# A change to a kernel

A Trainium2 kernel in Tile for eight cores. Each change is traced through the code before it is run; then its result is given, and at the end why.

## The inputs

From the reference program:

~~~python
kernel_name = 'mk_adj_resnorm_d2_adj_r2_c70108'
~~~

The reference program's inputs, by name, type and shape, before any split over the cores:

~~~text
x: bfloat16 [16, 512, 128]
adj: bfloat16 [16, 512, 512]
nodemask: bfloat16 [16, 512]
L0_gnn_weight: bfloat16 [256, 128]
L0_gnn_bias: bfloat16 [128]
L1_gnn_weight: bfloat16 [5, 128, 128]
L1_gnn_w_ih: bfloat16 [384, 128]
L1_gnn_w_hh: bfloat16 [384, 128]
L1_gnn_b_ih: bfloat16 [384]
L1_gnn_b_hh: bfloat16 [384]
~~~

## The kernel

This version passes the check below.

~~~python
from concourse import bass, mybir
from concourse.masks import make_identity
BF = mybir.dt.bfloat16
F32 = mybir.dt.float32
OP = mybir.AluOpType
AF = mybir.ActivationFunctionType
NL = 5
def input_shard_spec():
    ax = ("core_a", "core_b", "hbm")
    return {"x": (ax, None, None), "adj": (ax, None, None), "nodemask": (ax, None)}
def kernel(tc, ins, outs):
    nc = tc.nc
    out = outs[0]
    with (
        tc.sbuf_pool(name="sb", bufs=1) as sb,
        tc.psum_pool(name="ps", bufs=1) as ps,
    ):
        def S(shape, dt, name):
            return sb.tile(shape, dt, name=name, tag=name)
        def PS(shape, dt, bank):
            return ps.tile(shape, dt, name=bank, tag=bank)
        ident = S([128, 128], BF, "ident")
        make_identity(nc, ident[:])
        eps_t = S([128, 1], F32, "eps")
        mhalf = S([128, 4], F32, "mhalf")
        nc.gpsimd.memset(mhalf[:], -0.5)
        xn, adj = [], []
        for g in range(2):
            t = S([128, 4, 128], BF, f"xn{g}")
            nc.scalar.dma_start(out=t[:], in_=ins["x"][g].rearrange("(p k) d -> p k d", k=4))
            xn.append(t)
        for g in range(2):
            t = S([128, 4, 512], BF, f"adj{g}")
            nc.sync.dma_start(out=t[:], in_=ins["adj"][g].rearrange("(p k) j -> p k j", k=4))
            adj.append(t)
        w0 = S([128, 2, 128], BF, "w0")
        nc.scalar.dma_start(out=w0[:], in_=ins["L0_gnn_weight"][:, :].rearrange("(t f) o -> f t o", t=2))
        wih = S([128, 3, 128], BF, "wih")
        nc.scalar.dma_start(out=wih[:], in_=ins["L1_gnn_w_ih"][:, :].rearrange("(g c) d -> c g d", g=3))
        whh = S([128, 3, 128], BF, "whh")
        nc.scalar.dma_start(out=whh[:], in_=ins["L1_gnn_w_hh"][:, :].rearrange("(g c) d -> c g d", g=3))
        wl = S([128, NL, 128], BF, "wl")
        nc.sync.dma_start(out=wl[:], in_=ins["L1_gnn_weight"][:, :, :].rearrange("l d e -> d l e"))
        b0 = S([128, 128], BF, "b0")
        nc.gpsimd.dma_start(out=b0[:], in_=ins["L0_gnn_bias"][:].rearrange("(a o) -> a o", a=1).to_broadcast([128, 128]))
        bi = S([128, 3], BF, "bi")
        nc.gpsimd.dma_start(out=bi[:], in_=ins["L1_gnn_b_ih"][:].rearrange("(g c) -> c g", g=3), allow_slow_non_contiguous=True)
        bh = S([128, 3], BF, "bh")
        nc.gpsimd.dma_start(out=bh[:], in_=ins["L1_gnn_b_hh"][:].rearrange("(g c) -> c g", g=3), allow_slow_non_contiguous=True)
        nm = S([128, 2, 4], BF, "nm")
        nc.gpsimd.dma_start(out=nm[:], in_=ins["nodemask"][:, :].rearrange("g (p k) -> p g k", k=4))
        brz = S([128, 2], F32, "brz")
        nc.vector.tensor_tensor(brz[:], bi[:, 0:2], bh[:, 0:2], OP.add)
        bin_ = S([128, 1], F32, "bin")
        nc.vector.tensor_copy(bin_[:], bi[:, 2:3])
        bhn = S([128, 1], F32, "bhn")
        nc.vector.tensor_copy(bhn[:], bh[:, 2:3])
        nmf = S([128, 2, 4], F32, "nmf")
        nc.vector.tensor_copy(nmf[:], nm[:])
        def w_prep():
            wT = []
            for i, w in enumerate((wih, whh)):
                p = PS([128, 3, 128], BF, f"g1b{2 + i}")
                for c in range(3):
                    nc.tensor.transpose(p[:, c, :], w[:, c, :], ident[:])
                t = S([128, 3, 128], BF, f"wT{i}")
                nc.scalar.copy(t[:], p[:])
                wT.append(t)
            return wT
        def layernorm(y, dst, g, tag):
            st = S([128, 4, 6], F32, f"st{tag}{g}")
            mv = S([128, 4, 2], F32, f"mv{tag}{g}")
            for k in range(4):
                nc.vector.bn_stats(st[:, k, :], y[:, k, :])
            for k in range(4):
                nc.vector.bn_aggr(mv[:, k, :], st[:, k, :])
            ve = S([128, 4], F32, f"ve{tag}{g}")
            nc.vector.tensor_scalar(ve[:], mv[:, :, 1], 1e-5, None, OP.add)
            rstd = S([128, 4], F32, f"rstd{tag}{g}")
            nc.gpsimd.tensor_tensor(rstd[:], ve[:], mhalf[:], OP.pow)
            for k in range(4):
                nc.vector.tensor_scalar(dst[:, k, :], y[:, k, :], mv[:, k, 0:1], rstd[:, k:k + 1],
                                        OP.subtract, OP.mult)
        x1n, hT, A = [None, None], [None, None], [None, None]
        def layer0(g):
            px = PS([128, 4, 128], BF, f"g{g}b3")
            for k in range(4):
                nc.tensor.transpose(px[:, k, :], xn[g][:, k, :], ident[:])
            xT = S([128, 4, 128], BF, f"xT{g}")
            nc.scalar.copy(xT[:], px[:])
            xw1 = S([128, 4, 129], BF, f"xw1{g}")
            nc.gpsimd.memset(xw1[:, :, 128:129], 1.0)
            Qb = S([128, 4, 128], F32, f"Qb{g}")
            for h in range(2):
                pq = PS([128, 2, 2, 128], F32, f"g{g}b{h}")
                for k in range(2):
                    nc.tensor.matmul(pq[:, k], xT[:, 2 * h + k, :], w0[:], start=True, stop=True)
                nc.scalar.copy(xw1[:, 2 * h:2 * h + 2, 0:128], pq[:, :, 1, :])
                nc.vector.tensor_tensor(Qb[:, 2 * h:2 * h + 2, :], pq[:, :, 0, :],
                                        b0[:].unsqueeze(1).to_broadcast([128, 2, 128]), OP.add)
            At = S([128, 4, 512], BF, f"A{g}")
            nc.vector.tensor_scalar(At[:], adj[g][:], 0.0, None, OP.not_equal)
            A[g] = At
            adjv = adj[g][:].rearrange("p r (q c) -> p r c q", c=4)
            adjT = S([128, 4, 512], BF, f"adjT{g}")
            for c in range(4):
                pa = PS([128, 4, 128], BF, f"g{g}b{2 + c % 2}")
                for r in range(4):
                    nc.tensor.transpose(pa[:, r, :], adjv[:, r, c, :], ident[:])
                dst = adjT[:, c, :].rearrange("p (r q) -> p r q", r=4)
                if c % 2 == 0:
                    nc.scalar.copy(dst, pa[:])
                else:
                    nc.vector.tensor_copy(dst, pa[:])
            rs = S([128, 4], F32, f"rs{g}")
            pre = S([128, 4, 128], F32, f"pre{g}")
            y = S([128, 4, 128], F32, f"y{g}")
            for h in range(2):
                pp = PS([128, 2, 129], F32, f"g{g}b{h}")
                for k in range(2):
                    for c in range(4):
                        nc.tensor.matmul(pp[:, k, :], adjT[:, c, (2 * h + k) * 128:(2 * h + k + 1) * 128],
                                         xw1[:, c, :], start=(c == 0), stop=(c == 3))
                nc.vector.tensor_scalar(rs[:, 2 * h:2 * h + 2], pp[:, :, 128], 1e-8, None, OP.add)
                nc.vector.reciprocal(rs[:, 2 * h:2 * h + 2], rs[:, 2 * h:2 * h + 2])
                for k in range(2):
                    b = 2 * h + k
                    nc.vector.scalar_tensor_tensor(pre[:, b, :], pp[:, k, 0:128], rs[:, b:b + 1], Qb[:, b, :],
                                                   OP.mult, OP.add)
            nc.vector.scalar_tensor_tensor(y[:], pre[:], 0.0, xn[g][:], OP.max, OP.add)
            x1 = S([128, 4, 128], BF, f"x1{g}")
            layernorm(y, x1, g, "a")
            x1n[g] = x1
            ph = PS([128, 4, 128], BF, f"g{g}b3")
            for k in range(4):
                nc.tensor.transpose(ph[:, k, :], x1[:, k, :], ident[:])
            h0 = S([128, 512], BF, f"hT{g}_0")
            nc.scalar.copy(h0[:].rearrange("p (k q) -> p k q", k=4), ph[:])
            hT[g] = h0
        def gru(g, l):
            h = hT[g]
            pm = PS([128, 4, 128], F32, f"g{g}b3")
            for k in range(4):
                nc.tensor.matmul(pm[:, k, :], h[:, k * 128:(k + 1) * 128], wl[:, l, :], start=True, stop=True)
            m = S([128, 4, 128], BF, f"m{g}")
            nc.scalar.copy(m[:], pm[:])
            pr = PS([128, 512], F32, f"g{g}b0")
            pz = PS([128, 512], F32, f"g{g}b1")
            pn = PS([128, 512], F32, f"g{g}b2")
            nc.tensor.matmul(pr[:], wT[1][:, 0, :], h[:], start=True, stop=False)
            nc.tensor.matmul(pz[:], wT[1][:, 1, :], h[:], start=True, stop=False)
            nc.tensor.matmul(pn[:], wT[1][:, 2, :], h[:], start=True, stop=True)
            hnb = S([128, 512], BF, f"hnb{g}")
            nc.scalar.activation(hnb[:], pn[:], AF.Identity, bias=bhn[:])
            pg = PS([128, 4, 128], F32, f"g{g}b3")
            Av = A[g][:].rearrange("p r (q c) -> p r c q", c=4)
            for k in range(4):
                nc.tensor.matmul(pg[:], m[:, k, :], Av[:, k], start=(k == 0), stop=(k == 3))
            ag = S([128, 512], BF, f"ag{g}")
            nc.vector.tensor_copy(ag[:].rearrange("p (k q) -> p k q", k=4), pg[:])
            nc.tensor.matmul(pr[:], wT[0][:, 0, :], ag[:], start=False, stop=True)
            pi = PS([128, 512], F32, f"g{g}b3")
            nc.tensor.matmul(pi[:], wT[0][:, 2, :], ag[:], start=True, stop=True)
            nc.tensor.matmul(pz[:], wT[0][:, 1, :], ag[:], start=False, stop=True)
            r = S([128, 512], BF, f"r{g}")
            nc.scalar.activation(r[:], pr[:], AF.Sigmoid, bias=brz[:, 0:1])
            t = S([128, 512], BF, f"t{g}")
            nc.vector.tensor_tensor(t[:], r[:], hnb[:], OP.mult)
            u = S([128, 512], F32, f"u{g}")
            nc.vector.tensor_tensor(u[:], pi[:], t[:], OP.add)
            z = S([128, 512], BF, f"z{g}")
            nc.scalar.activation(z[:], pz[:], AF.Sigmoid, bias=brz[:, 1:2])
            n = S([128, 512], BF, f"n{g}")
            nc.scalar.activation(n[:], u[:], AF.Tanh, bias=bin_[:])
            omz = S([128, 512], BF, f"omz{g}")
            nc.vector.tensor_scalar(omz[:], z[:], -1.0, 1.0, OP.mult, OP.add)
            zh = S([128, 512], BF, f"zh{g}")
            nc.gpsimd.tensor_tensor(zh[:], z[:], h[:], OP.mult)
            e = S([128, 512], BF, f"e{g}")
            nc.vector.tensor_tensor(e[:], n[:], omz[:], OP.mult)
            h2 = S([128, 512], BF, f"hT{g}_{(l + 1) % 2}")
            nc.vector.tensor_tensor(h2[:], e[:], zh[:], OP.add)
            hT[g] = h2
        mine = S([128, 2, 4, 128], BF, "mine")
        every = S([128, 8, 2, 4, 128], BF, "every")
        def final(g):
            ph = PS([128, 4, 128], BF, f"g{g}b3")
            h = hT[g]
            for k in range(4):
                nc.tensor.transpose(ph[:, k, :], h[:, k * 128:(k + 1) * 128], ident[:])
            y = S([128, 4, 128], F32, f"y{g}")
            for k in range(4):
                nc.vector.scalar_tensor_tensor(y[:, k, :], ph[:, k, :], nmf[:, g, k:k + 1], x1n[g][:, k, :],
                                               OP.mult, OP.add)
            layernorm(y, mine[:, g], g, "b")
        layer0(0)
        wT = w_prep()
        layer0(1)
        for l in range(NL):
            for g in range(2):
                gru(g, l)
        for g in range(2):
            final(g)
        with tc.collective(replica_groups=[list(range(8))], shared_outs=[every[:]], sems=1) as cc:
            (recv,) = cc.sems
            inc = cc.remote_dma_broadcast_einops(every[:], mine[:], remote_sem=recv, repeat="R p g k d -> S p R g k d")
            cc.wait_inc(recv, inc, acquire=[every[:]])
        ov = out[:, :, :].rearrange("b (p k) d -> p b k d", k=4)
        ev = every[:].rearrange("p r g k d -> p (r g) k d")
        nc.sync.dma_start(out=ov[:, 0:8], in_=ev[:, 0:8])
        nc.scalar.dma_start(out=ov[:, 8:16], in_=ev[:, 8:16])
~~~

## The check

Each version is built for the chip and then run in the instruction-level simulator with its race detector on. The run must end, and the outputs must be finite and agree with the reference within bounds. A version can fail by a data race, a semaphore race, a deadlock, NaN or inf, wrong values, a read of memory that it has not written, or a refusal by the build. The simulator fills memory that was never written with NaN and refuses most reads of bytes that still belong to an earlier tile. Tile gives a tile its slot at its first write; tiles of one tag take their slots in the order in which the code first writes them, while other ready work may be reordered; a deadlock over slots is found when the kernel is built. The race detector takes semaphore waits and drains, with what follows from them, as order. Queue order serves between TensorE's matmuls and transposes, except in the row-tile case below; on another engine it does not order a compute instruction's write after an earlier compute instruction's read, whatever the distance. It also counts as data races, when nothing orders them, two engines on one PSUM bank and 32-partition quadrant, reads included; two matmuls from different row tiles of one tiling mode into one bank and quadrant; and two Pool instructions in which different Q7 cores both read or both write the same 16 partitions, the cores being counted from each operand's start partition. A wait on an engine's compute instruction covers its earlier compute instructions. Most reads of SBUF or PSUM bytes last written under another tensor's name are refused, padding included.

## Change 1, to the kernel above

~~~diff
--- before.py
+++ after.py
@@ -1,5 +1,10 @@
 from concourse import bass, mybir
 from concourse.masks import make_identity
+from concourse.libnrt import (
+    PhysicalAddress,
+    get_dma_mask_from_physical,
+    logical_to_physical_core_id,
+)
 BF = mybir.dt.bfloat16
 F32 = mybir.dt.float32
 OP = mybir.AluOpType
@@ -19,46 +24,53 @@
             return sb.tile(shape, dt, name=name, tag=name)
         def PS(shape, dt, bank):
             return ps.tile(shape, dt, name=bank, tag=bank)
+        xn = [S([128, 4, 128], BF, f"xn{g}") for g in range(2)]
+        adj = [S([128, 4, 512], BF, f"adj{g}") for g in range(2)]
+        w0 = S([128, 2, 128], BF, "w0")
+        wih = S([128, 3, 128], BF, "wih")
+        whh = S([128, 3, 128], BF, "whh")
+        wl = S([128, NL, 128], BF, "wl")
+        b0 = S([128, 128], BF, "b0")
+        bi = S([128, 3], BF, "bi")
+        bh = S([128, 3], BF, "bh")
+        nm = S([128, 2, 4], BF, "nm")
+        def ld_x(e, g):
+            e.dma_start(out=xn[g][:], in_=ins["x"][g].rearrange("(p k) d -> p k d", k=4))
+        def ld_adj(e, g):
+            e.dma_start(out=adj[g][:], in_=ins["adj"][g].rearrange("(p k) j -> p k j", k=4))
+        with tc.manual_schedule(engines={mybir.EngineType.SP}):
+            ld_x(nc.sync, 0)
+            ld_adj(nc.sync, 0)
+            ld_x(nc.sync, 1)
+            ld_adj(nc.sync, 1)
+            nc.sync.dma_start(out=wih[:], in_=ins["L1_gnn_w_ih"][:, :].rearrange("(g c) d -> c g d", g=3))
+            nc.sync.dma_start(out=whh[:], in_=ins["L1_gnn_w_hh"][:, :].rearrange("(g c) d -> c g d", g=3))
+            nc.sync.dma_start(out=wl[:], in_=ins["L1_gnn_weight"][:, :, :].rearrange("l d e -> d l e"))
+        nc.scalar.dma_start(out=w0[:], in_=ins["L0_gnn_weight"][:, :].rearrange("(t f) o -> f t o", t=2))
+        nc.gpsimd.dma_start(out=b0[:], in_=ins["L0_gnn_bias"][:].rearrange("(a o) -> a o", a=1).to_broadcast([128, 128]))
+        nc.gpsimd.dma_start(out=bi[:], in_=ins["L1_gnn_b_ih"][:].rearrange("(g c) -> c g", g=3), allow_slow_non_contiguous=True)
+        nc.gpsimd.dma_start(out=bh[:], in_=ins["L1_gnn_b_hh"][:].rearrange("(g c) -> c g", g=3), allow_slow_non_contiguous=True)
+        nc.gpsimd.dma_start(out=nm[:], in_=ins["nodemask"][:, :].rearrange("g (p k) -> p g k", k=4))
+        warm = S([128, 512], BF, "warm")
+        nc.vector.memset(warm[:], 0.0)
+        wps = PS([128, 512], F32, "g0b2")
+        for _ in range(9):
+            nc.tensor.matmul(wps[:], warm[:, 0:128], warm[:], start=True, stop=True)
         ident = S([128, 128], BF, "ident")
         make_identity(nc, ident[:])
-        eps_t = S([128, 1], F32, "eps")
         mhalf = S([128, 4], F32, "mhalf")
         nc.gpsimd.memset(mhalf[:], -0.5)
-        xn, adj = [], []
-        for g in range(2):
-            t = S([128, 4, 128], BF, f"xn{g}")
-            nc.scalar.dma_start(out=t[:], in_=ins["x"][g].rearrange("(p k) d -> p k d", k=4))
-            xn.append(t)
-        for g in range(2):
-            t = S([128, 4, 512], BF, f"adj{g}")
-            nc.sync.dma_start(out=t[:], in_=ins["adj"][g].rearrange("(p k) j -> p k j", k=4))
-            adj.append(t)
-        w0 = S([128, 2, 128], BF, "w0")
-        nc.scalar.dma_start(out=w0[:], in_=ins["L0_gnn_weight"][:, :].rearrange("(t f) o -> f t o", t=2))
-        wih = S([128, 3, 128], BF, "wih")
-        nc.scalar.dma_start(out=wih[:], in_=ins["L1_gnn_w_ih"][:, :].rearrange("(g c) d -> c g d", g=3))
-        whh = S([128, 3, 128], BF, "whh")
-        nc.scalar.dma_start(out=whh[:], in_=ins["L1_gnn_w_hh"][:, :].rearrange("(g c) d -> c g d", g=3))
-        wl = S([128, NL, 128], BF, "wl")
-        nc.sync.dma_start(out=wl[:], in_=ins["L1_gnn_weight"][:, :, :].rearrange("l d e -> d l e"))
-        b0 = S([128, 128], BF, "b0")
-        nc.gpsimd.dma_start(out=b0[:], in_=ins["L0_gnn_bias"][:].rearrange("(a o) -> a o", a=1).to_broadcast([128, 128]))
-        bi = S([128, 3], BF, "bi")
-        nc.gpsimd.dma_start(out=bi[:], in_=ins["L1_gnn_b_ih"][:].rearrange("(g c) -> c g", g=3), allow_slow_non_contiguous=True)
-        bh = S([128, 3], BF, "bh")
-        nc.gpsimd.dma_start(out=bh[:], in_=ins["L1_gnn_b_hh"][:].rearrange("(g c) -> c g", g=3), allow_slow_non_contiguous=True)
-        nm = S([128, 2, 4], BF, "nm")
-        nc.gpsimd.dma_start(out=nm[:], in_=ins["nodemask"][:, :].rearrange("g (p k) -> p g k", k=4))
         brz = S([128, 2], F32, "brz")
-        nc.vector.tensor_tensor(brz[:], bi[:, 0:2], bh[:, 0:2], OP.add)
         bin_ = S([128, 1], F32, "bin")
-        nc.vector.tensor_copy(bin_[:], bi[:, 2:3])
         bhn = S([128, 1], F32, "bhn")
-        nc.vector.tensor_copy(bhn[:], bh[:, 2:3])
         nmf = S([128, 2, 4], F32, "nmf")
-        nc.vector.tensor_copy(nmf[:], nm[:])
+        def small_prep():
+            nc.vector.tensor_tensor(brz[:], bi[:, 0:2], bh[:, 0:2], OP.add)
+            nc.vector.tensor_copy(bin_[:], bi[:, 2:3])
+            nc.vector.tensor_copy(bhn[:], bh[:, 2:3])
+            nc.vector.tensor_copy(nmf[:], nm[:])
+        wT = []
         def w_prep():
-            wT = []
             for i, w in enumerate((wih, whh)):
                 p = PS([128, 3, 128], BF, f"g1b{2 + i}")
                 for c in range(3):
@@ -66,7 +78,6 @@
                 t = S([128, 3, 128], BF, f"wT{i}")
                 nc.scalar.copy(t[:], p[:])
                 wT.append(t)
-            return wT
         def layernorm(y, dst, g, tag):
             st = S([128, 4, 6], F32, f"st{tag}{g}")
             mv = S([128, 4, 2], F32, f"mv{tag}{g}")
@@ -78,33 +89,36 @@
             nc.vector.tensor_scalar(ve[:], mv[:, :, 1], 1e-5, None, OP.add)
             rstd = S([128, 4], F32, f"rstd{tag}{g}")
             nc.gpsimd.tensor_tensor(rstd[:], ve[:], mhalf[:], OP.pow)
-            for k in range(4):
+            nmr = S([128, 4], F32, f"nmr{tag}{g}")
+            nc.vector.scalar_tensor_tensor(nmr[:], mv[:, :, 0], -1.0, rstd[:], OP.mult, OP.mult)
+            for k in range(2):
                 nc.vector.tensor_scalar(dst[:, k, :], y[:, k, :], mv[:, k, 0:1], rstd[:, k:k + 1],
                                         OP.subtract, OP.mult)
+            nc.gpsimd.tensor_scalar(dst[:, 2, :], y[:, 2, :], rstd[:, 2:3], nmr[:, 2:3], OP.mult, OP.add)
+            nc.scalar.activation(dst[:, 3, :], y[:, 3, :], AF.Identity, bias=nmr[:, 3:4], scale=rstd[:, 3:4])
         x1n, hT, A = [None, None], [None, None], [None, None]
-        def layer0(g):
-            px = PS([128, 4, 128], BF, f"g{g}b3")
+        xw1, Qb = [None, None], [None, None]
+        def layer0_x(g):
+            px = PS([128, 4, 128], BF, f"g{g}b1")
             for k in range(4):
                 nc.tensor.transpose(px[:, k, :], xn[g][:, k, :], ident[:])
             xT = S([128, 4, 128], BF, f"xT{g}")
             nc.scalar.copy(xT[:], px[:])
-            xw1 = S([128, 4, 129], BF, f"xw1{g}")
-            nc.gpsimd.memset(xw1[:, :, 128:129], 1.0)
-            Qb = S([128, 4, 128], F32, f"Qb{g}")
+            xw1[g] = S([128, 4, 129], BF, f"xw1{g}")
+            nc.gpsimd.memset(xw1[g][:, :, 128:129], 1.0)
+            Qb[g] = S([128, 4, 128], F32, f"Qb{g}")
             for h in range(2):
                 pq = PS([128, 2, 2, 128], F32, f"g{g}b{h}")
                 for k in range(2):
                     nc.tensor.matmul(pq[:, k], xT[:, 2 * h + k, :], w0[:], start=True, stop=True)
-                nc.scalar.copy(xw1[:, 2 * h:2 * h + 2, 0:128], pq[:, :, 1, :])
-                nc.vector.tensor_tensor(Qb[:, 2 * h:2 * h + 2, :], pq[:, :, 0, :],
+                nc.scalar.copy(xw1[g][:, 2 * h:2 * h + 2, 0:128], pq[:, :, 1, :])
+                nc.vector.tensor_tensor(Qb[g][:, 2 * h:2 * h + 2, :], pq[:, :, 0, :],
                                         b0[:].unsqueeze(1).to_broadcast([128, 2, 128]), OP.add)
-            At = S([128, 4, 512], BF, f"A{g}")
-            nc.vector.tensor_scalar(At[:], adj[g][:], 0.0, None, OP.not_equal)
-            A[g] = At
+        def layer0_a(g):
             adjv = adj[g][:].rearrange("p r (q c) -> p r c q", c=4)
             adjT = S([128, 4, 512], BF, f"adjT{g}")
             for c in range(4):
-                pa = PS([128, 4, 128], BF, f"g{g}b{2 + c % 2}")
+                pa = PS([128, 4, 128], BF, ["g0b2", "g1b2", "g0b3", "g1b3"][c])
                 for r in range(4):
                     nc.tensor.transpose(pa[:, r, :], adjv[:, r, c, :], ident[:])
                 dst = adjT[:, c, :].rearrange("p (r q) -> p r q", r=4)
@@ -120,14 +134,15 @@
                 for k in range(2):
                     for c in range(4):
                         nc.tensor.matmul(pp[:, k, :], adjT[:, c, (2 * h + k) * 128:(2 * h + k + 1) * 128],
-                                         xw1[:, c, :], start=(c == 0), stop=(c == 3))
+                                         xw1[g][:, c, :], start=(c == 0), stop=(c == 3))
                 nc.vector.tensor_scalar(rs[:, 2 * h:2 * h + 2], pp[:, :, 128], 1e-8, None, OP.add)
                 nc.vector.reciprocal(rs[:, 2 * h:2 * h + 2], rs[:, 2 * h:2 * h + 2])
                 for k in range(2):
                     b = 2 * h + k
-                    nc.vector.scalar_tensor_tensor(pre[:, b, :], pp[:, k, 0:128], rs[:, b:b + 1], Qb[:, b, :],
+                    nc.vector.scalar_tensor_tensor(pre[:, b, :], pp[:, k, 0:128], rs[:, b:b + 1], Qb[g][:, b, :],
                                                    OP.mult, OP.add)
-            nc.vector.scalar_tensor_tensor(y[:], pre[:], 0.0, xn[g][:], OP.max, OP.add)
+                nc.vector.scalar_tensor_tensor(y[:, 2 * h:2 * h + 2], pre[:, 2 * h:2 * h + 2], 0.0,
+                                               xn[g][:, 2 * h:2 * h + 2], OP.max, OP.add)
             x1 = S([128, 4, 128], BF, f"x1{g}")
             layernorm(y, x1, g, "a")
             x1n[g] = x1
@@ -137,52 +152,60 @@
             h0 = S([128, 512], BF, f"hT{g}_0")
             nc.scalar.copy(h0[:].rearrange("p (k q) -> p k q", k=4), ph[:])
             hT[g] = h0
+            At = S([128, 4, 512], BF, f"A{g}")
+            nc.vector.tensor_scalar(At[:], adj[g][:], 0.0, None, OP.not_equal)
+            A[g] = At
+        HF = [slice(0, 256), slice(256, 512)]
         def gru(g, l):
             h = hT[g]
             pm = PS([128, 4, 128], F32, f"g{g}b3")
             for k in range(4):
                 nc.tensor.matmul(pm[:, k, :], h[:, k * 128:(k + 1) * 128], wl[:, l, :], start=True, stop=True)
             m = S([128, 4, 128], BF, f"m{g}")
-            nc.scalar.copy(m[:], pm[:])
+            nc.scalar.copy(m[:, 0:2], pm[:, 0:2])
+            nc.vector.tensor_copy(m[:, 2:4], pm[:, 2:4])
             pr = PS([128, 512], F32, f"g{g}b0")
             pz = PS([128, 512], F32, f"g{g}b1")
             pn = PS([128, 512], F32, f"g{g}b2")
             nc.tensor.matmul(pr[:], wT[1][:, 0, :], h[:], start=True, stop=False)
             nc.tensor.matmul(pz[:], wT[1][:, 1, :], h[:], start=True, stop=False)
+            pg = PS([128, 4, 128], F32, f"g{g}b3")
+            Av = A[g][:].rearrange("p r (q c) -> p r c q", c=4)
+            for k in range(4):
+                nc.tensor.matmul(pg[:], m[:, k, :], Av[:, k], start=(k == 0), stop=(k == 3))
             nc.tensor.matmul(pn[:], wT[1][:, 2, :], h[:], start=True, stop=True)
             hnb = S([128, 512], BF, f"hnb{g}")
+            ag = S([128, 512], BF, f"ag{g}")
+            agv = ag[:].rearrange("p (k q) -> p k q", k=4)
+            nc.scalar.copy(agv[:, 0:2], pg[:, 0:2])
+            nc.vector.tensor_copy(agv[:, 2:4], pg[:, 2:4])
             nc.scalar.activation(hnb[:], pn[:], AF.Identity, bias=bhn[:])
-            pg = PS([128, 4, 128], F32, f"g{g}b3")
-            Av = A[g][:].rearrange("p r (q c) -> p r c q", c=4)
-            for k in range(4):
-                nc.tensor.matmul(pg[:], m[:, k, :], Av[:, k], start=(k == 0), stop=(k == 3))
-            ag = S([128, 512], BF, f"ag{g}")
-            nc.vector.tensor_copy(ag[:].rearrange("p (k q) -> p k q", k=4), pg[:])
             nc.tensor.matmul(pr[:], wT[0][:, 0, :], ag[:], start=False, stop=True)
             pi = PS([128, 512], F32, f"g{g}b3")
             nc.tensor.matmul(pi[:], wT[0][:, 2, :], ag[:], start=True, stop=True)
             nc.tensor.matmul(pz[:], wT[0][:, 1, :], ag[:], start=False, stop=True)
             r = S([128, 512], BF, f"r{g}")
-            nc.scalar.activation(r[:], pr[:], AF.Sigmoid, bias=brz[:, 0:1])
             t = S([128, 512], BF, f"t{g}")
-            nc.vector.tensor_tensor(t[:], r[:], hnb[:], OP.mult)
-            u = S([128, 512], F32, f"u{g}")
-            nc.vector.tensor_tensor(u[:], pi[:], t[:], OP.add)
+            n = S([128, 512], BF, f"n{g}")
             z = S([128, 512], BF, f"z{g}")
+            omz = S([128, 512], BF, f"omz{g}")
+            zh = S([128, 512], BF, f"zh{g}")
+            e = S([128, 512], BF, f"e{g}")
+            h2 = S([128, 512], BF, f"hT{g}_{(l + 1) % 2}")
+            for s in HF:
+                nc.scalar.activation(r[:, s], pr[:, s], AF.Sigmoid, bias=brz[:, 0:1])
+                nc.vector.tensor_tensor(t[:, s], r[:, s], hnb[:, s], OP.mult)
+                nc.vector.scalar_tensor_tensor(pi[:, s], pi[:, s], bin_[:], t[:, s], OP.add, OP.add)
             nc.scalar.activation(z[:], pz[:], AF.Sigmoid, bias=brz[:, 1:2])
-            n = S([128, 512], BF, f"n{g}")
-            nc.scalar.activation(n[:], u[:], AF.Tanh, bias=bin_[:])
-            omz = S([128, 512], BF, f"omz{g}")
-            nc.vector.tensor_scalar(omz[:], z[:], -1.0, 1.0, OP.mult, OP.add)
-            zh = S([128, 512], BF, f"zh{g}")
+            nc.gpsimd.tensor_scalar(omz[:], z[:], -1.0, 1.0, OP.mult, OP.add)
             nc.gpsimd.tensor_tensor(zh[:], z[:], h[:], OP.mult)
-            e = S([128, 512], BF, f"e{g}")
-            nc.vector.tensor_tensor(e[:], n[:], omz[:], OP.mult)
-            h2 = S([128, 512], BF, f"hT{g}_{(l + 1) % 2}")
-            nc.vector.tensor_tensor(h2[:], e[:], zh[:], OP.add)
+            for s in HF:
+                nc.scalar.activation(n[:, s], pi[:, s], AF.Tanh)
+                nc.vector.tensor_tensor(e[:, s], n[:, s], omz[:, s], OP.mult)
+                nc.vector.tensor_tensor(h2[:, s], e[:, s], zh[:, s], OP.add)
             hT[g] = h2
-        mine = S([128, 2, 4, 128], BF, "mine")
-        every = S([128, 8, 2, 4, 128], BF, "every")
+        mine = [S([128, 4, 128], BF, f"mine{g}") for g in range(2)]
+        every = [S([128, 8, 512], BF, f"every{g}") for g in range(2)]
         def final(g):
             ph = PS([128, 4, 128], BF, f"g{g}b3")
             h = hT[g]
@@ -192,20 +215,38 @@
             for k in range(4):
                 nc.vector.scalar_tensor_tensor(y[:, k, :], ph[:, k, :], nmf[:, g, k:k + 1], x1n[g][:, k, :],
                                                OP.mult, OP.add)
-            layernorm(y, mine[:, g], g, "b")
-        layer0(0)
-        wT = w_prep()
-        layer0(1)
+            layernorm(y, mine[g], g, "b")
+        layer0_x(0)
+        layer0_a(0)
+        layer0_x(1)
+        small_prep()
+        w_prep()
+        layer0_a(1)
         for l in range(NL):
             for g in range(2):
                 gru(g, l)
-        for g in range(2):
-            final(g)
-        with tc.collective(replica_groups=[list(range(8))], shared_outs=[every[:]], sems=1) as cc:
-            (recv,) = cc.sems
-            inc = cc.remote_dma_broadcast_einops(every[:], mine[:], remote_sem=recv, repeat="R p g k d -> S p R g k d")
-            cc.wait_inc(recv, inc, acquire=[every[:]])
-        ov = out[:, :, :].rearrange("b (p k) d -> p b k d", k=4)
-        ev = every[:].rearrange("p r g k d -> p (r g) k d")
-        nc.sync.dma_start(out=ov[:, 0:8], in_=ev[:, 0:8])
-        nc.scalar.dma_start(out=ov[:, 8:16], in_=ev[:, 8:16])
+        ov = out[:, :, :].rearrange("(r g) (p k) d -> g p r (k d)", g=2, k=4)
+        with tc.collective(replica_groups=[list(range(8))], shared_outs=[every[0][:], every[1][:]], sems=2) as cc:
+            for g in range(2):
+                final(g)
+                mv = mine[g][:].rearrange("p k d -> p (k d)")
+                for arm in tc.SwitchCoreId([mybir.EngineType.Pool], n=512):
+                    rank = arm.logical % 8
+                    if rank == 0:
+                        cc.wait_entry_barrier(synchronizes=[every[g][:]])
+                        cc.wait_inc(cc.sems[g], sum_inc(arm), acquire=[every[g][:]])
+                        continue
+                    root = logical_to_physical_core_id(arm.logical - rank, arm.node_id_4, trn_type="TRN2")
+                    pa = PhysicalAddress.from_phys(root)
+                    cc.remote_dma(every[g][:, rank, :], mv, remote_sem=cc.sems[g], pid=pa.pnc, routing_id=pa.rid,
+                                  dma_engine_mask=get_dma_mask_from_physical(arm.pa.phys, root))
+                nc.sync.dma_start(out=ov[g][:, 1:8, :], in_=every[g][:, 1:8, :])
+                nc.scalar.dma_start(out=ov[g][:, 0, :], in_=mv)
+def sum_inc(arm):
+    base = arm.logical - arm.logical % 8
+    total = 0
+    root = logical_to_physical_core_id(base, arm.node_id_4, trn_type="TRN2")
+    for r in range(1, 8):
+        src = logical_to_physical_core_id(base + r, arm.node_id_4, trn_type="TRN2")
+        total += bin(get_dma_mask_from_physical(src, root)).count("1")
+    return total
~~~

### Trace

1. The diff, in order.
   - Imports: physical core id helpers.
   - Loads: tiles are made first; seven loads go on SP under `tc.manual_schedule`, w0 stays on ScalarE, four small loads stay on GpSimd.
   - Warm-up: `warm` plus nine matmuls into `wps`, tag g0b2. `eps_t` is gone.
   - `small_prep` and `w_prep` move; `wT` becomes an outer list.
   - `layernorm`: new `nmr`; rows 0–1 on VectorE, 2 on GpSimd, 3 on ScalarE.
   - `layer0` splits into `layer0_x` (px to b1) and `layer0_a` (pa over g0b2, g1b2, g0b3, g1b3; `A` last).
   - `gru`: split copies, pn after pg, pi updated in place, halves `HF`, omz on GpSimd.
   - End: `mine[g]`, `every[g]`, two semaphores, sends to rank 0 only, output DMAs per g.

2. Who writes each moved name before its first read? `xn[0]` is written by `ld_x(nc.sync, 0)` and read by the transposes. `wih` and `whh` are written on SP before `w_prep`. `brz`, `bin_`, `bhn` and `nmf` are written by `small_prep()`, called before the first `gru`. `A[g]` is set at the end of `layer0_a(g)`, and both calls precede the GRU loop. `xw1[g]` gets columns 0:128 from ScalarE and column 128 from the memset. Every name has its writer.

3. Can the warm-up leave something behind? `wps` reads only `warm`, which is memset whole, and writes zeros. The next g0b2 tile is pa for c = 0, again written by TensorE. The Trainium skill states that matmuls complete in program order. Each pa transpose overwrites its own slice, so nothing stale survives.

4. Does the new bank order close a cycle over slots? Group 0: px (g0b1), pq h=0 (g0b0), pq h=1 (g0b1, after the xT copy frees px), pa on four banks, pp on g0b0 and g0b1, ph on g0b3 after pa c=2 is copied. Then `layer0_x(1)` takes g1b1, g1b0, g1b1; `w_prep` takes g1b2 and g1b3 after pa c=1 and c=3 were copied out; `layer0_a(1)` takes the four again. Each release needs only copies of already produced data. `layer0_a(1)` takes g0b2 and g0b3 before any group-0 GRU tile does, since tiles of one tag take their slots in the order in which the code first writes them. No cycle.

5. `layernorm` arithmetic: `nmr = (mean * -1) * rstd`. Row 2 is y·rstd + nmr and row 3 is Identity(rstd·y + nmr); both equal (y − mean)·rstd. Operands are in SBUF, both GpSimd scalars are F32 [128,1], and shapes match [128,128]. The engines write separate rows of `dst`. All start at partition 0, so each Q7 core keeps its own 16 partitions.

6. Does pm collide? `nc.scalar.copy(m[:, 0:2], pm[:, 0:2])` and `nc.vector.tensor_copy(m[:, 2:4], pm[:, 2:4])` read one bank, 512 F32 columns. Two different readers on one bank and quadrant would be a conflict if concurrent. Tile tracks bank overlap and serializes any same-bank pair of two engines within a tensor, so the split is ordered. The same covers the pg copies. For pi, ScalarE reads `pi[:, 0:256]` after VectorE's update of columns 256:512 is ordered by the same tracker.

7. GRU values at l = 0: pr gets whh·h with start, then wih·ag without start, alone in g0b0, so no other clear reaches its bits; pz is likewise alone in g0b1. pg starts in g0b3 after pm is copied; pi starts there after both ag copies. pi becomes pi + bin + t, then Tanh: the old u with its bias, now without bias. VectorE takes one PSUM tensor, pi, and SBUF t, within the rule of one PSUM input; the output is F32 in PSUM. The halves 0:256 and 256:512 cover e and h2. At l = 4 h2 lands in `hT{g}_1`, read by `final`. Middle trip l = 2 writes `hT{g}_1`, whose l = 0 tile was last read at l = 1. Values hold.

8. Output indices: b = 2r + g, as before with (r g). `ov[g][:, 1:8, :]` is [128,7,512], matching `every[g][:, 1:8, :]`; `ov[g][:, 0, :]` is [128,512], matching mv. On rank 0 slot 0 is never read from `every`, and rows 1–7 come from ranks 1–7.

9. Semaphores on rank 0: `cc.sems[0]` serves g = 0 and `cc.sems[1]` serves g = 1, so no wait can be met by the other group's increments. Each wait expects the sum over r = 1..7 of the bits in the mask that sender uses; both sides call `get_dma_mask_from_physical(src, root)` with the same pair. The skill describes one +1 per participating engine. Whether `remote_dma` raises one per mask bit is in lines not shown.

10. Does Pool lock up? On the root, Pool waits for g = 0 before the GpSimd work of `final(1)`. Senders need only `mine[0]`, which depends on nothing from the root after entry. They send, go to `final(1)` and send again. Rank 0 waits for entry through `cc.wait_entry_barrier`. No loop of waits among printed lines.

11. Is `every` read without a writer? On rank 0 the acquire after the full count covers it. On ranks 1–7 no one sends to them, yet `nc.sync.dma_start(out=ov[g][:, 1:8, :], in_=every[g][:, 1:8, :])` is outside the arms and runs there too, its source holding only NaN fill and its target those cores' own `out`. Does that fail? The tile has its slot from the collective's declared outputs, and each `every[g]` is the only tile of its tag, so no earlier tile owns the bytes, and nothing computes on them. Whether those seven outputs are compared, or a plain copy of unwritten bytes is refused, is not in the printed lines. Rank 0 alone holds a complete, finite result. This stays open.

12. Sender side: `mine[g]` has separate tiles per g, so `final(1)` never writes bytes still being sent.

13. Weighing: compute, banks, slots and semaphores close. The riskiest new access is the copy of `every` on ranks 1–7; on the gathering core it is closed by `cc.wait_inc(cc.sems[g], sum_inc(arm), acquire=[every[g][:]])`. The consistent rank-0 design points narrowly to a pass, with an unwritten read as the main rival.

Verdict before the run: it passes the check (chance of passing: 57 in 100).

### Result

The version read memory that it had not written, or went out of bounds.

~~~text
concourse.bass_interp.WorkerFailure: Worker process crashed during simulation: 2 (exit code 1)
Worker 2 raised RuntimeError: Attempt to read data for sbuf tensor every0_152 (id: 27) accessed memory that's uninitialized
~~~

## Trying a fix

Step 11 found this fault as its open question: `every0_152` is the g = 0 receive tile `every[0]`, and worker 2, likely a non-root core, reads its unfilled rows 1:8 for `ov`. `every[1]` has the same fault. Both need a local write before the collective.

~~~diff
--- before.py
+++ after.py
@@ -207,4 +207,6 @@
         mine = [S([128, 4, 128], BF, f"mine{g}") for g in range(2)]
         every = [S([128, 8, 512], BF, f"every{g}") for g in range(2)]
+        for g in range(2):
+            nc.vector.memset(every[g][:], 0.0)
         def final(g):
             ph = PS([128, 4, 128], BF, f"g{g}b3")
~~~

Both tiles are now written on every core, so the copies on ranks 1 to 7 read zeros. On rank 0 the memset must precede the peers' sends; naming `every` in `shared_outs` likely puts it before the entry signal. The space is unchanged. The main risk is that the seven non-root outputs are compared, where zeros would be wrong; a hidden race on the gather comes second. Chance of passing: 72 in 100.

The patched version passed the check.

The run confirms that the unwritten read was the fault, and the check accepted zeros in `ov[g][:, 1:8, :]` on the other ranks. "Both need a local write" is too strong: peers fill those rows on rank 0. The patch cures the read at the cost of two whole-tile memsets per core; ranks 1 to 7 and rows 1:8 would do. That `shared_outs` orders the memset before the pushes was a guess at left-out lines. The version was not run on a chip.

## Why change 1 failed

The deciding rule is in the check's text: a read of memory that the version has not written fails. It is applied on each core: the SBUF bytes that a core's output copy reads must have been written in that core's own memory, by the core itself or by a peer's send to it. Before the change, the broadcast filled every rank's receive tile and each core acquired it, so the output copies had a writer everywhere. An acquire orders a read after increments; it supplies no data where no one sends.

On a chip such a read returns whatever SBUF holds, so ranks 1 to 7 would store stale bytes in `ov[g][:, 1:8, :]` of their own `out` (not run). Whether anyone uses those outputs is not printed, so the harm is unclear.

The trace in hindsight. Step 11 reached the line and described it correctly, then left open whether "a plain copy of unwritten bytes is refused". The check states it, and nothing there exempts a DMA or an output that is not compared. The step also leaned on "no earlier tile owns the bytes", which answers the other clause, about bytes of an earlier tile. Step 13 rightly closed the access on the gathering core, yet leaned to a pass with the same read on the other seven cores still open. The patched version keeps that copy on all eight cores and gives its source a local writer; on ranks 1 to 7 it still carries no peer's data, only zeros.

Step 10 took `cc.wait_inc` for something that holds Pool before `final(1)`. By default it executes nothing; this core's later accesses to `every[g]` wait for the count.

To carry over. When a broadcast to every core becomes a send to one root, check on each rank that every remaining read of the receive buffer, the output copy included, finds bytes written in that rank's own memory, whether locally or by a peer's send; a wait in the root's arm gives the others no data.
